# A change to a kernel

A Trainium2 kernel in raw Bass. Each change is traced through the code before it is run; then its result is given, and at the end why.

## The inputs

From the reference program:

~~~python
kernel_name = 'mk_decoder_postln_d1_seqx_r4_ef8fb2'
~~~

The reference program's inputs, by name, type and shape:

~~~text
x: float32 [16, 256, 256]
ctx_1024: float32 [16, 77, 256]
L0_attn_in_w: float32 [512, 256]
L0_attn_in_b: float32 [512]
L0_attn_conv_w: float32 [512, 1, 4]
L0_attn_conv_b: float32 [512]
L0_attn_xp_w: float32 [32, 512]
L0_attn_xp_b: float32 [32]
L0_attn_out_w: float32 [256, 16]
L0_attn_out_b: float32 [256]
L0_xattn_gamma_media: float32 [256]
L0_xattn_beta_media: float32 [256]
L0_xattn_gamma_lat: float32 [256]
L0_xattn_beta_lat: float32 [256]
L0_xattn_Wq: float32 [256, 1024]
L0_xattn_bq: float32 [1024]
L0_xattn_Wkv: float32 [256, 2048]
L0_xattn_bkv: float32 [2048]
L0_xattn_Wo: float32 [1024, 256]
L0_xattn_bo: float32 [256]
L0_ffn_expert_embeddings: float32 [8, 256]
L0_ffn_first_linear: float32 [8, 512, 256]
L0_ffn_second_linear: float32 [8, 256, 512]
~~~

## The kernel

This version passes the check below. Parts that the changes do not touch are left out, as marked.

~~~python
import concourse.bass as bass
from concourse import mybir
from contextlib import ExitStack
class Event:
    def __init__(self, sem):
        self.sem, self.count, self.at = sem, 0, {}
    def post(self, key, n):
        self.count += n
        self.at[key] = self.count
    def __call__(self, key):
        return self.sem, self.at[key]
class Ring:
    def __init__(self, banks):
        self.banks, self.n, self.freed = banks, 0, {}
    def take(self):
        b = self.banks[self.n % len(self.banks)]
        self.n += 1
        waits = []
        if b in self.freed:
            waits.append(self.freed.pop(b))
        self.last = b
        return b, waits
    def free(self, b, wait):
        self.freed[b] = wait
def decoder_block(nc, x, xT, ctx_in, inwT, outwT, wq, wkv, wo, w1T, w2T, small, rows, const, out):
    F32, F32R, BF16, U32 = mybir.dt.float32, mybir.dt.float32r, mybir.dt.bfloat16, mybir.dt.uint32
    ALU, ACT, AX = mybir.AluOpType, mybir.ActivationFunctionType, mybir.AxisListType
    Ident, Copy, Exp, Tanh, Relu = ACT.Identity, ACT.Copy, ACT.Exp, ACT.Tanh, ACT.Relu
    B, S, D, M, H, DH = 16, 256, 256, 77, 8, 128
    N = B * S
# ... lines 31 to 37 stand in the diff
    xt_v = xT.rearrange("(k p) t -> p k t", p=128)
    x_v = x.rearrange("(t p) d -> p t d", p=128)
    out_v = out.rearrange("(t p) d -> p t d", p=128)
    queue = {n: [] for n in ("sync", "tensor", "scalar", "vector", "gpsimd")}
    def put(engine, fn, waits=(), post=None):
        if post is not None:
            ev, key, n = (*post, 1)[:3]
            ev.post(key, n)
            post = (ev.sem, n)
        queue[engine].append((list(waits), fn, post))
    def pe(fn, waits=(), post=None):
        put("tensor", fn, waits, post)
    def act(fn, waits=(), post=None):
        put("scalar", fn, waits, post)
    def dve(fn, waits=(), post=None):
        put("vector", fn, waits, post)
    def pool(fn, waits=(), post=None):
        put("gpsimd", fn, waits, post)
    def sp(fn, waits=(), post=None):
        put("sync", fn, waits, post)
    stack = ExitStack()
    with stack:
        def sb(name, shape, dt=F32):
            return stack.enter_context(nc.sbuf_tensor(name, shape, dt))
        def ev(name):
            return Event(stack.enter_context(nc.semaphore(name)))
        def evs(name, n):
            return [ev(f"{name}{i}") for i in range(n)]
        def dram(name, shape, dt=F32):
            return nc.dram_tensor(name, shape, dt).ap()
        slots_d = dram("slots_d", [E * CAP, ROW])
        acc_d = dram("acc_d", [N + CAP, D])
# ... lines 70 to 76 stand in the diff
        o = 0
        def take(n):
            nonlocal o
            o += n
            return sm[:, o - n:o]
        in_b, conv_b, bq_s, bkv_s, xpb = take(4), take(4), take(8), take(16), take(1)
        conv_w = take(16).rearrange("p (m j) -> p m j", m=4)
        ET = take(16).rearrange("p (k e) -> p k e", k=2)
# ... lines 85 to 91 stand in the diff
        bqs = sb("bqs", [128, 8])
        xpw = sb("xpw", [128, 4, 80])
        owr = sb("owr", [128, D], F32R)
# ... lines 95 to 97 left out
        wo_r = sb("wo_r", [128, 2, 8, D], F32R)
        NST = 4
        stage = [sb(f"stage{i}", [128, 1024]) for i in range(NST)]
        xts = sb("xts", [128, 2, S])
# ... lines 102 to 108 stand in the diff
        at, bb, zb, tb = ab[0:16, 0, :], ab[0:16, 1, :], ab[32:48, 0, :], ab[32:48, 1, :]
        ys = sb("ys", [16, S])
        ysr = sb("ysr", [128, S], F32R)
# ... lines 112 to 121 stand in the diff
        xr = [sb(f"xr{i}", [128, 2, D]) for i in range(3)]
        kvin = [sb(f"kvin{i}", [128, 2, 2, 336], F32R) for i in range(2)]
        q_r = [sb(f"q_r{i}", [128, 2, S], F32R) for i in range(2)]
        k_r = [sb(f"k_r{i}", [128, 2, 336], F32R) for i in range(2)]
        v_r = sb("v_r", [128, 2, 3, 1024], F32R)
        p_s = [sb(f"p_s{i}", [128, 2, 384]) for i in range(2)]
        nmx = [sb(f"nmx{i}", [128, 2]) for i in range(2)]
        ssum = [sb(f"ssum{i}", [128, 2]) for i in range(2)]
# ... lines 130 to 136 stand in the diff
        mx = sb("mx", [128, 2, 8])
        mi = sb("mi", [128, 2, 8], U32)
        rt = sb("rt", [128, 8, 2])
        idf = sb("idf", [128, 2, 2])
        oh = sb("oh", [128, 2, 2, 8])
        ohm = sb("ohm", [128, 2, 8])
        mkb = sb("mkb", [128, 2, 8], BF16)
        mac = [sb(f"mac{i}", [128, 8], BF16) for i in range(2)]
# ... lines 145 to 151 stand in the diff
        ps = stack.enter_context(nc.psum_tensor("ps", [128, 8, 512], F32))
        ring = Ring([3, 4, 5, 6, 7])
        WB = 2
        ld_c = evs("ld_c", 4)
        ld_w = evs("ld_w", NST)
# ... lines 157 to 163 stand in the diff
        def chain(fns, waits=(), post=None):
            for i, fn in enumerate(fns):
                last = i == len(fns) - 1
                p = post if last and post is not None else (vself, vcount[0])
                dve(fn, waits, p)
                waits = [p[0](p[1])]
                vcount[0] += 1
        def chained(fns, waits=(), post=None):
            for i, fn in enumerate(fns):
# ... lines 173 to 188 stand in the diff
        chunks += [wq[k * 128:(k + 1) * 128, :] for k in range(2)]
        chunks += [wkv[k * 128:(k + 1) * 128, c * 1024:(c + 1) * 1024] for c in range(2) for k in range(2)]
        wo_v = wo.rearrange("(h p) n -> p h n", p=128)
# ... lines 192 to 205 left out
        def load_chunk(i):
# ... lines 207 to 210 left out
            sp(lambda e: e.dma_start(dst, src), waits, (ld_w[i % NST], i, 16))
        split_done = {}
        def split_chunk(i, lo, waits=()):
            st, (hi_r, lo_r) = stage[i % NST][:], dest[i]
            s = SCALE if 1 <= i <= 2 else 1.0
            act(lambda e: e.activation(hi_r, st, Copy, scale=s), [ld_w[i % NST](i), *waits], (w_hi, i))
            if lo == "vector":
                dve(lambda e: e.scalar_tensor_tensor(out=lo_r, in0=st, scalar=s, in1=hi_r.bitcast(F32), op0=ALU.mult, op1=ALU.subtract),
                    [w_hi(i)], (w_lo, i))
                split_done[i] = w_lo(i)
            else:
                pool(lambda e: e.tensor_tensor(lo_r, st, hi_r.bitcast(F32), ALU.subtract), [w_hi(i)], (w_lop, i))
                split_done[i] = w_lop(i)
        def load_x(b):
            sp(lambda e: e.dma_start(xb[b % 2], x_v[:, 2 * b:2 * b + 2, :]),
               [kvl_t(b - 2)] if b >= 2 else [], (ld_x[b % 2], b, 16))
            sp(lambda e: e.dma_start(cx[b % 2][:], ctx_in[b]),
# ... lines 228 to 234 stand in the diff
        cn_d, gm1, gm2, kvl_t, kvl_h, kvl_d, kvc_t, kvc_h, kvc_d = (
            ev(n) for n in ("cn_d", "gm1", "gm2", "kvl_t", "kvl_h", "kvl_d", "kvc_t", "kvc_h", "kvc_d"))
        load_chunk(0)
# ... lines 238 to 253 stand in the diff
        for i in range(2):
            pool(lambda e, i=i: e.memset(kvin[i][:].bitcast(F32), 0.0), post=(e_pc, "kvin"))
            pool(lambda e, i=i: e.memset(p_s[i][:, :, NK:384], 0.0), post=(e_pc, "p_s"))
        pool(lambda e: e.memset(v_r[:, :, 2, :].bitcast(F32), 0.0), post=(e_pc, "v_r"))
        dve(lambda e: e.tensor_scalar(cw[:], conv_w, 0.5, None, op0=ALU.mult), [ld_c[0](0)], (e_vc, "cw"))
        dve(lambda e: e.tensor_scalar(cb[:], conv_b, 0.5, None, op0=ALU.mult), post=(e_vc, "cb"))
        dve(lambda e: e.tensor_scalar(xpbh[:], xpb, 0.5, None, op0=ALU.mult), post=(e_vc, "xpbh"))
        dve(lambda e: e.tensor_scalar(bqs[:], bq_s, SCALE, None, op0=ALU.mult), post=(e_vc, "bqs"))
        def late_constants():
            dve(lambda e: e.tensor_copy(xpw[:, :, 0:16], xpw_s[:, :, 0:16]), [e_pc("xpw1")], (e_vc, "xpwa"))
# ... lines 264 to 280 stand in the diff
                    for i in range(2):
                        m = 2 * half + i
                        n = 0
                        for k in range(2):
                            for u, w in SPLIT:
                                last = e.matmul(ps[:, bank, i * S:(i + 1) * S], inw_r[:, w, k, m * 128:(m + 1) * 128],
                                                xt_r[:, u, k, :], start=(n == 0), stop=(n == 5))
                                n += 1
                    return last
                pe(in_proj, waits + [xt_lo(b), split_done[0]], (h_mm, (b, half)))
# ... lines 291 to 319 left out
            bank, waits = ring.take()
            XP = ps[0:80, bank, 0:S]
            def xp_proj(e):
                for m in range(4):
                    last = e.matmul(XP, xpw[:, m, :], z[:, m, :], start=(m == 0), stop=(m == 3))
                return last
            pe(xp_proj, waits + [h_d((b, 1)), e_vc("xpwb")], (xp_mm, b))
# ... lines 327 to 339 left out
            act(lambda e: e.activation(ysr[0:16, :], ys[:], Copy), [ys_d(b)] + ([o_mm(b - 1)] if b else [e_pc("ysr")]))
            act(lambda e: e.activation(ysr[32:48, :], ys[:], Copy), post=(ysh, b))
            yield 4
            dve(lambda e: e.tensor_tensor(ysr[64:80, :], ys[:], ysr[0:16, :].bitcast(F32), ALU.subtract), [ysh(b)], (ysl, b))
            yield 5
            bank_o, waits = ring.take()
            def out_proj(e):
                for t in range(2):
# ... lines 348 to 354 stand in the diff
                dve(lambda e, t=t: e.bn_stats(st1[:, t, :], X[:, t, :]), [r1_d(b)], (vself, ("s1", b, t)))
                yield 1
            dve(lambda e: e.bn_stats(st1[0:M, 2, :], cx[b % 2][:]), [ld_cx[b % 2](b)], (vself, ("s1", b, 2)))
            yield 1
            for t in range(3):
                n = M if t == 2 else 128
# ... lines 361 to 392 stand in the diff
                    last = e.transpose(ps[:, bank_c, k * S:k * S + M], cx[b % 2][:, k * 128:(k + 1) * 128], cst[0:M, 0:M])
                return last
            pe(ctx_t, waits + [gm2(b), ld_c[1](0)], (kvc_t, b))
            C = ps[:, bank_c, :].rearrange("p (k s) -> p k s", k=2)[:, :, 0:M]
            act(lambda e: e.activation(kv[:, 0, :, S:NK], C, Copy), [kvc_t(b)] + ([e_pc("kvin")] if b < 2 else []), (kvc_h, b))
            dve(lambda e: e.tensor_tensor(kv[:, 1, :, S:NK], C, kv[:, 0, :, S:NK].bitcast(F32), ALU.subtract), [kvc_h(b)], (kvc_d, b))
            ring.free(bank_c, kvc_d(b))
            yield 6
            bank_l, waits = ring.take()
            def ln_t(e):
                for k in range(2):
                    for t in range(2):
                        last = e.transpose(ps[:, bank_l, k * S + t * 128:k * S + (t + 1) * 128], X[:, t, k * 128:(k + 1) * 128], ident)
# ... lines 406 to 416 left out
        v_mm, v_h, v_l = ev("v_mm"), ev("v_h"), ev("v_l")
        def project(g, w_r, col, n, dst, bias, mm, hi, lo, weights):
            b = g // H
            kv = kvin[b % 2]
            bank, waits = ring.take()
            Z = ps[:, bank, 0:n]
            def mms(e):
                i = 0
                for k in range(2):
                    for w, u in SPLIT:
                        last = e.matmul(Z, w_r[:, w, k, col:col + 128], kv[:, u, k, 0:n], start=(i == 0), stop=(i == 5))
# ... lines 428 to 440 left out
        def values(b, half, kt):
            n = 128 if kt < 2 else M
            kv = kvin[b % 2]
            bank, waits = ring.take()
            Z = ps[0:n, bank, :]
            c = half * 512
            def mms(e):
                i = 0
                for k in range(2):
                    for w, u in SPLIT:
                        last = e.matmul(Z, kv[:, u, k, kt * 128:kt * 128 + n], wkv_r[:, w, k, 1024 + c:1024 + c + 512], start=(i == 0), stop=(i == 5))
                        i += 1
                return last
# ... lines 454 to 461 stand in the diff
                def mms(e, t=t):
                    i = 0
                    for u, w in SPLIT:
                        last = e.matmul(ps[:, t, 0:NK + 1], q[:, u, t * 128:(t + 1) * 128], k[:, w, 0:NK + 1], start=(i == 0), stop=(i == 2))
                        i += 1
                    return last
                pe(mms, [q_l(g), k_l(g)] + ([p_d((g - 1, t))] if g else []), (s_mm, (g, t)))
            for t in range(2):
                dve(lambda e, t=t: e.tensor_reduce(nmx[g % 2][:, t:t + 1], ps[:, t, 0:NK], AX.X, ALU.max, negate=True),
# ... lines 471 to 478 left out
        def transposes(g, part):
            p, pt = p_s[g % 2], pt_r[g % 2]
            for kts in (((0, 1), (2,))[part],):
                bank, waits = ring.take()
                n = len(kts) * S
                def mms(e, kts=kts, bank=bank):
                    for i, kt in enumerate(kts):
                        for t in range(2):
                            last = e.transpose(ps[:, bank, i * S + t * 128:i * S + (t + 1) * 128], p[:, t, kt * 128:(kt + 1) * 128], ident)
# ... lines 488 to 490 left out
                pe(mms, waits + [pn_d(g), ld_c[1](0)], (t_mm, key))
# ... lines 492 to 495 left out
        def weighted(g):
            b, h = g // H, g % H
            pt, od = pt_r[g % 2], o_r[g % 2]
            bank, waits = ring.take()
            Z = ps[:, bank, 0:S]
            c = h * 128
            bias = bkv_s[:, 8 + h:9 + h]
            def mms(e):
                i = 0
                for kt in range(3):
                    for w, u in SPLIT:
                        last = e.matmul(Z, v_r[:, w, kt, c:c + 128], pt[:, u, kt, :], start=(i == 0), stop=(i == 8))
                        i += 1
                return last
            pe(mms, waits + [t_l((g, 1)), v_l((b, h // 4, 2))], (av_mm, g))
# ... lines 511 to 513 left out
            ring.free(bank, ao_l(g))
        def output(g):
            b, h = g // H, g % H
            od = o_r[g % 2]
            def mms(e):
                for t in range(2):
                    for n, (u, w) in enumerate(SPLIT):
                        last = e.matmul(ps[:, WB, t * D:(t + 1) * D], od[:, u, t * 128:(t + 1) * 128], wo_r[:, w, h, :],
# ... lines 522 to 537 stand in the diff
                yield 1
# ... lines 539 to 557 stand in the diff
            ring.free(bank, x2_c(b))
            yield 6
            bank1, waits = ring.take()
            def logits(e):
                for k in range(2):
                    last = e.matmul(ps[0:8, bank1, 0:S], ET[:, k, :], x2t[:, k, :], start=(k == 0), stop=(k == 1))
                return last
            pe(logits, waits + [x2_c(b)], (dt_mm, b))
            act(lambda e: e.activation(dts[:], ps[0:8, bank1, 0:S], Copy), [dt_mm(b)] + ([dt_t(b - 1)] if b else []), (dt_c, b))
# ... lines 567 to 586 stand in the diff
            act(lambda e: e.activation(ee, dd, Exp), [vself(("d", b))], (e_d, b))
            dve(lambda e: e.tensor_copy(idf[:], mi[:, :, 0:2]), [mi_d(b)], (vself, ("i", b)))
            yield 1
            for r in range(2):
                dve(lambda e, r=r: e.tensor_tensor(oh[:, r, :, :], iota8, idf[:, :, r:r + 1].to_broadcast([128, 2, 8]), ALU.is_equal),
                    [vself(("i", b))], (vself, ("oh", b)))
                yield 1
            yield from chained([lambda e: e.tensor_scalar(ss, ee, 1.0, None, op0=ALU.add),
                                lambda e: e.reciprocal(w1, ss),
# ... lines 596 to 603 left out
            bank3, waits = ring.take()
            cum = ps[:, bank3, 0:16].rearrange("p (t e) -> p t e", t=2)
            def positions(e):
                for t in range(2):
# ... lines 608 to 611 left out
                    last = e.matmul(c, oneb[:], mac[b % 2][:], start=False, stop=True)
                return last
            pe(positions, waits + [mk_d(b)] + ([mc_d(b - 1)] if b else [e_vc("trib"), e_pc("mac")]), (cu_mm, b))
# ... lines 615 to 620 left out
            ring.free(bank3, vself(("r", b)))
            yield 1
            dve(lambda e: e.tensor_tensor(qs[:, 0, :, :], qs[:, 0, :, :], qs[:, 1, :, :], ALU.add), [vself(("r", b))], (vself, ("t", b)))
            yield 1
            dve(lambda e: e.tensor_tensor(oh[:, :, :, :], oh[:, :, :, :], qs[:, 0, :, :].unsqueeze(1).to_broadcast([128, 2, 2, 8]), ALU.mult),
                [vself(("t", b))], (vself, ("u", b)))
            yield 1
            dve(lambda e: e.tensor_reduce(slf[:], oh[:], AX.X, ALU.add), [vself(("u", b))], (vself, ("v", b)))
            yield 1
# ... lines 630 to 645 stand in the diff
                if entry[1] <= 0:
# ... lines 647 to 665 stand in the diff
        for t in range(-LEAD, G + 10):
            b, h = t // H, t % H
            if (t + LEAD) % H == 0 and (t + LEAD) // H < B:
                background.append([phase1((t + LEAD) // H), 0])
# ... lines 670 to 672 left out
                if c + NST - 1 < NW:
                    load_chunk(c + NST - 1)
            if t == -5:
# ... lines 676 to 681 stand in the diff
                    background.append([router((t - 2) // H), 0])
            spread()
            spread()
# ... lines 685 to 697 left out
                if 0 <= t < G:
                    transposes(t, part)
                spread()
# ... lines 701 to 709 stand in the diff
            if t == G - 1:
                for i in range(NW, NW + NST):
                    load_chunk(i)
# ... lines 713 to 719 stand in the diff
        hm = v_r[:].rearrange("p i k n -> p (i k n)")[:, 0:4096].rearrange("p (i m n) -> p i m n", i=2, m=4)
        ym = [z[:].rearrange("p t d -> p t d"), th[:].rearrange("p t d -> p t d")]
        def load_slots(x_):
            waits = [sc_d(B - 1), st_acc(B - 1), st_dump(0)]
            if x_ >= 2:
                waits += [l2_done[x_ - 2], add_d(x_ - 2), xm_t((x_ - 2, 1))]
            sp(lambda e: e.dma_start(xm[x_ % 2], slots_d[x_ * CAP:(x_ + 1) * CAP, :].rearrange("(t p) d -> p t d", p=128)), waits, (ld_m[x_ % 2], x_, 16))
        l2_done = {}
        def expert_split(x_, lo="gpsimd"):
# ... lines 729 to 734 left out
        def expert_in(x_):
            X, xt = xm[x_ % 2], xt_m[x_ % 2]
            for k in range(2):
                bank, waits = ring.take()
                def tr(e, k=k, bank=bank):
                    for t in range(4):
                        last = e.transpose(ps[:, bank, t * 128:(t + 1) * 128], X[:, t, k * 128:(k + 1) * 128], ident)
                    return last
                key = (x_, k)
                pe(tr, waits + [ld_m[x_ % 2](x_)], (xm_t, key))
# ... lines 745 to 747 left out
        def expert_up(x_):
            xt = xt_m[x_ % 2]
            w = MW[x_ % 3][:, 0:2048].rearrange("p (i k n) -> p i k n", i=2, k=2)
            for m in range(4):
                bank, waits = ring.take()
                def mms(e, m=m, bank=bank):
                    i = 0
                    for k in range(2):
                        for u, v in SPLIT:
                            last = e.matmul(ps[:, bank, :], w[:, u, k, m * 128:(m + 1) * 128], xt[:, v, k, :], start=(i == 0), stop=(i == 5))
                            i += 1
                    return last
                key = (x_, m)
                pe(mms, waits + [xm_l((x_, 1)), split_done[NW + 2 * x_]], (l1_mm, key))
                act(lambda e, m=m, bank=bank: e.activation(hm[:, 0, m, :], ps[:, bank, :], Relu), [l1_mm(key)], (hm_h, key))
                dve(lambda e, m=m, bank=bank: e.scalar_tensor_tensor(out=hm[:, 1, m, :], in0=ps[:, bank, :], scalar=0.0, in1=hm[:, 0, m, :].bitcast(F32),
# ... lines 764 to 770 stand in the diff
                def mms(e, half=half, bank=bank):
                    for j in range(2):
                        t = 2 * half + j
                        i = 0
                        for m in range(4):
                            for u, v in SPLIT:
                                last = e.matmul(ps[:, bank, j * D:(j + 1) * D], hm[:, u, m, t * 128:(t + 1) * 128], w[:, v, m, :], start=(i == 0), stop=(i == 11))
                                i += 1
                    return last
                key = (x_, half)
                pe(mms, waits + [hm_l((x_, 3)), split_done[NW + 2 * x_ + 1]], (l2_mm, key))
# ... lines 782 to 789 stand in the diff
                pool(lambda e, t=t: e.indirect_dma_start(acc_d, bass.IndirectOffsetOnAxis(X[:, t, D:D + 1].bitcast(U32), 0), Y[:, t, :], None,
                                                         bounds_check=N + CAP - 1, oob_is_err=True, compute_op=ALU.add),
                     [ym_a((x_, t))] + ([add_d(x_ - 1)] if x_ else []), (add_d, x_, 16))
# ... lines 793 to 797 left out
        for x_ in range(E):
# ... lines 799 to 807 left out
        NF = len(fin)
# ... lines 809 to 831 left out
        def run(engine, name):
            seen = {}
            for waits, fn, post in queue[name]:
                for sem, value in waits:
                    if seen.get(id(sem), 0) < value:
                        engine.wait_ge(sem, value)
                        seen[id(sem)] = value
# ... lines 839 to 849 left out
        def _(e):
            run(e, "scalar")
        @block.vector
        def _(e):
            run(e, "vector")
        @block.gpsimd
        def _(e):
            run(e, "gpsimd")
def kernel(**inputs):
# ... lines 859 to 864 left out
    def columns(v):
        return np.ascontiguousarray(v.reshape(-1, 128).T)
    def two(v, p):
        return np.ascontiguousarray(v.reshape(p, 128, -1).transpose(1, 0, 2).reshape(128, -1))
    xpb = np.zeros((128, 1), f)
    xpb[0:16, 0], xpb[32:48, 0] = a["L0_attn_xp_b"][:16], a["L0_attn_xp_b"][16:]
    eight = np.arange(8, dtype=f)
    tiled = lambda v: np.ascontiguousarray(np.broadcast_to(np.concatenate([v, v]), (128, 16)))
    small = np.concatenate([
# ... lines 874 to 884 stand in the diff
    }
    arrays = {k: np.ascontiguousarray(v) for k, v in arrays.items()}
    nc = bacc.Bacc("TRN2", target_bir_lowering=False, num_devices=1)
    args = [nc.dram_tensor(k, v.shape, mybir.dt.from_np(v.dtype), kind="ExternalInput").ap() for k, v in arrays.items()]
    args.append(nc.dram_tensor("out", (4096, 256), mybir.dt.float32, kind="ExternalOutput").ap())
    decoder_block(nc, *args)
    r = run_bass_kernel_spmd(nc, [arrays], core_ids=[0])
    return np.asarray(r.results[0]["out"]).reshape(16, 256, 256)
~~~

## The check

Each version is built for the chip and then run in the instruction-level simulator with its race detector on. The run must end, and the outputs must be finite and agree with the reference within bounds. A version can fail by a data race, a semaphore race, a deadlock, NaN or inf, wrong values, a read of memory that it has not written, or a refusal by the build. The simulator fills memory that was never written with NaN and refuses most reads of bytes that still belong to an earlier tile. The race detector takes semaphore waits and drains, with what follows from them, as order. Queue order serves between TensorE's matmuls and transposes, except in the row-tile case below; on another engine it does not order a compute instruction's write after an earlier compute instruction's read, whatever the distance. It also counts as data races, when nothing orders them, two engines on one PSUM bank and 32-partition quadrant, reads included; two matmuls from different row tiles of one tiling mode into one bank and quadrant; and two Pool instructions in which different Q7 cores both read or both write the same 16 partitions, the cores being counted from each operand's start partition. A wait on an engine's compute instruction covers its earlier compute instructions. Most reads of SBUF or PSUM bytes last written under another tensor's name are refused, padding included.

## Change 1, to the kernel above

~~~diff
--- before.py
+++ after.py
@@ -31,7 +31,7 @@
     G = B * H
     NK = S + M
     E, CAP = 8, 512
-    ROW = D + 2
+    ROW = D + 4
     SCALE = float(DH) ** -0.5
     EPS = 1e-5
     FAR = 8192.0
@@ -70,7 +70,7 @@
         NSM = small.shape[1]
         sm = sb("sm", [128, NSM])
         cst = sb("cst", [128, 256])
-        rw = sb("rw", [128, 6, D])
+        rw = sb("rw", [128, 5, D])
         ident = cst[:, 0:128]
         trib = sb("trib", [128, 128], BF16)
         oneb = sb("oneb", [128, 128], BF16)
@@ -85,7 +85,7 @@
         xpw_s = take(128).rearrange("p (m n) -> p m n", m=4)
         iota8 = take(16).rearrange("p (t e) -> p t e", t=2)
         ebase = take(16).rearrange("p (t e) -> p t e", t=2)
-        out_b, gl, bl, gm, bm, bo = (rw[:, i, :] for i in range(6))
+        gl, bl, gm, bm, bo = (rw[:, i, :] for i in range(5))
         cw = sb("cw", [128, 4, 4])
         cb = sb("cb", [128, 4])
         xpbh = sb("xpbh", [128, 1])
@@ -102,7 +102,8 @@
         xt_r = sb("xt_r", [128, 2, 2, S], F32R)
         xbt = sb("xbt", [128, 4 * ROW])
         xb = [xbt[:, i * 2 * D:(i + 1) * 2 * D].rearrange("p (t d) -> p t d", t=2) for i in range(2)]
-        hs = sb("hs", [128, 4, S + 3])
+        hst = sb("hst", [128, 4 * ROW])
+        hs = hst[:, 0:4 * (S + 3)].rearrange("p (m s) -> p m s", m=4)
         z = sb("z", [128, 4, S])
         th = sb("th", [128, 4, S])
         ab = sb("ab", [48, 2, S])
@@ -112,10 +113,7 @@
         cx = [sb(f"cx{i}", [M, D]) for i in range(2)]
         st1 = sb("st1", [128, 3, 6])
         mv1 = sb("mv1", [128, 3, 2])
-        nw1 = sb("nw1", [128, 4, 3])
-        st2 = sb("st2", [128, 2, 6])
-        mv2 = sb("mv2", [128, 2, 2])
-        nw2 = sb("nw2", [128, 4, 2])
+        nw1 = sb("nw1", [128, 4, 5])
         st3 = sb("st3", [128, 2, 6])
         mv3 = sb("mv3", [128, 2, 2])
         nw3 = sb("nw3", [128, 4, 2])
@@ -130,7 +128,7 @@
         rec = [sb(f"rec{i}", [128, 2]) for i in range(2)]
         pt_r = [sb(f"pt_r{i}", [128, 2, 3, S], F32R) for i in range(2)]
         o_r = [sb(f"o_r{i}", [128, 2, S], F32R) for i in range(2)]
-        xs = [sb(f"xs{r}", [128, 2, ROW]) for r in range(2)]
+        xs, zs = sb("xs", [128, 2, ROW]), sb("zs", [128, 2, ROW])
         x2t = sb("x2t", [128, 2, S])
         owf = x2t[:, 0, :]
         dts = sb("dts", [8, S])
@@ -145,7 +143,8 @@
         qs = sb("qs", [128, 3, 2, 8])
         slf = sb("slf", [128, 2, 2])
         slu = [sb(f"slu{i}", [128, 2, 2], U32) for i in range(2)]
-        xm = [hs[:].rearrange("p m s -> p (m s)")[:, 0:4 * ROW].rearrange("p (t d) -> p t d", t=4), xbt[:].rearrange("p (t d) -> p t d", t=4)]
+        xm = [hst[:].rearrange("p (t d) -> p t d", t=4), xbt[:].rearrange("p (t d) -> p t d", t=4)]
+        wvs = sb("wvs", [128, 2, 2, 4])
         st4 = sb("st4", [128, 2, 4, 6])
         mv4 = sb("mv4", [128, 4, 2])
         nw4 = [sb(f"nw4{i}", [128, 4, 4]) for i in range(2)]
@@ -157,7 +156,7 @@
         ld_xt, ld_x, ld_cx = ev("ld_xt"), evs("ld_x", 2), evs("ld_cx", 2)
         e_pc, e_vc, e_ac = ev("e_pc"), ev("e_vc"), ev("e_ac")
         w_hi, w_lo, w_lop = ev("w_hi"), ev("w_lo"), ev("w_lop")
-        vself = ev("vself")
+        vself, pself = ev("vself"), ev("pself")
         st_slot, st_dump = ev("st_slot"), ev("st_dump")
         SPLIT = ((0, 0), (0, 1), (1, 0))
         vcount = [0]
@@ -173,16 +172,40 @@
                 chain([fn], waits, post if i == len(fns) - 1 else (vself, ("k", vcount[0])))
                 waits = [vself(("k", vcount[0] - 1))] if i < len(fns) - 1 else []
                 yield 1
+        def newton_ops(nw, n):
+            y, t, v = nw[:, 0, 0:n], nw[:, 2, 0:n], nw[:, 3, 0:n]
+            return y, t, v, lambda e: e.tensor_scalar(y.bitcast(U32), v.bitcast(U32), -0.5, 1597463007.0, op0=ALU.mult, op1=ALU.add)
         def newton(mv, nw, n):
-            y, nm, t, v = nw[:, 0, 0:n], nw[:, 1, 0:n], nw[:, 2, 0:n], nw[:, 3, 0:n]
-            fns = [lambda e: e.tensor_scalar(v, mv[:, 0:n, 1], EPS, None, op0=ALU.add),
-                   lambda e: e.tensor_scalar(y.bitcast(U32), v.bitcast(U32), -0.5, 1597463007.0, op0=ALU.mult, op1=ALU.add)]
+            y, t, v, guess = newton_ops(nw, n)
+            fns = [lambda e: e.tensor_scalar(v, mv[:, 0:n, 1], EPS, None, op0=ALU.add), guess]
             for _ in range(3):
                 fns += [lambda e: e.tensor_tensor(t, y, y, ALU.mult),
                         lambda e: e.scalar_tensor_tensor(out=t, in0=t, scalar=-0.5, in1=v, op0=ALU.mult, op1=ALU.mult),
                         lambda e: e.scalar_tensor_tensor(out=y, in0=t, scalar=1.5, in1=y, op0=ALU.add, op1=ALU.mult)]
-            fns.append(lambda e: e.scalar_tensor_tensor(out=nm, in0=mv[:, 0:n, 0], scalar=-1.0, in1=y, op0=ALU.mult, op1=ALU.mult))
+            fns.append(lambda e: e.scalar_tensor_tensor(out=nw[:, 1, 0:n], in0=mv[:, 0:n, 0], scalar=-1.0, in1=y, op0=ALU.mult, op1=ALU.mult))
             return fns
+        def pool_newton(mv, nw, n, again, waits, post):
+            k = n + 2 if again else n
+            y, t, v, guess = newton_ops(nw, k)
+            fns = [lambda e: e.tensor_scalar(nw[:, 3, 0:n], mv[:, 0:n, 1], EPS, None, op0=ALU.add)]
+            if again:
+                fns.append(lambda e: e.tensor_scalar(nw[:, 3, n:k], mv[:, 0:2, 1], 1.0 + EPS, EPS * EPS, op0=ALU.mult, op1=ALU.add))
+            fns.append(guess)
+            for _ in range(3):
+                fns += [lambda e: e.tensor_tensor(t, y, y, ALU.mult),
+                        lambda e: e.tensor_tensor(t, t, v, ALU.mult),
+                        lambda e: e.tensor_scalar(t, t, -0.5, 1.5, op0=ALU.mult, op1=ALU.add),
+                        lambda e: e.tensor_tensor(y, y, t, ALU.mult)]
+            fns.append(lambda e: e.tensor_scalar(t, y, -1.0, None, op0=ALU.mult))
+            fns.append(lambda e: e.tensor_tensor(nw[:, 1, 0:n], mv[:, 0:n, 0], t[:, 0:n], ALU.mult))
+            if again:
+                fns.append(lambda e: e.tensor_tensor(nw[:, 1, n:k], mv[:, 0:2, 0], t[:, n:k], ALU.mult))
+            for i, fn in enumerate(fns):
+                last = i == len(fns) - 1
+                key = (id(post), post[1], i)
+                pool(fn, waits, post if last else (pself, key))
+                waits = [] if last else [pself(key)]
+                yield 1
         sp(lambda e: e.dma_start(sm[:], small), post=(ld_c[0], 0, 16))
         sp(lambda e: e.dma_start(xts[:], xt_v[:, :, 0:S]), post=(ld_xt, 0, 16))
         chunks = [inwT.rearrange("(k p) n -> p k n", p=128)]
@@ -228,7 +251,7 @@
                [kvc_t(b - 2)] if b >= 2 else [], (ld_cx[b % 2], b, 16))
         def load_xt(b):
             sp(lambda e: e.dma_start(xts[:], xt_v[:, :, b * S:(b + 1) * S]), [xt_lo(b - 1)], (ld_xt, b, 16))
-        xt_hi, xt_lo, xob = ev("xt_hi"), ev("xt_lo"), ev("xob")
+        xt_hi, xt_lo = ev("xt_hi"), ev("xt_lo")
         h_mm, h_ev, cv0, cv, th_d, h1_d, h_d = ev("h_mm"), ev("h_ev"), ev("cv0"), ev("cv"), ev("th_d"), ev("h1_d"), ev("h_d")
         xp_mm, ea, a_d, tb_d, sb_d, b_d, ys_d, ysh, ysl = (ev(n) for n in ("xp_mm", "ea", "a_d", "tb_d", "sb_d", "b_d", "ys_d", "ysh", "ysl"))
         o_mm, r1_d, ln1, x1_d, ln2, lnn_d, gl1, gl2, xr_d = (ev(n) for n in ("o_mm", "r1_d", "ln1", "x1_d", "ln2", "lnn_d", "gl1", "gl2", "xr_d"))
@@ -238,16 +261,17 @@
         sp(lambda e: e.dma_start(cst[:], const), post=(ld_c[1], 0, 16))
         load_x(0)
         load_x(1)
-        sp(lambda e: e.dma_start(rw[:], rows.rearrange("o (r d) -> o r d", r=6).to_broadcast([128, 6, D])), post=(ld_c[2], 0, 16))
+        sp(lambda e: e.dma_start(rw[:], rows.rearrange("o (r d) -> o r d", r=5).to_broadcast([128, 5, D])), post=(ld_c[2], 0, 16))
         pool(lambda e: e.memset(owf, 0.0), post=(e_pc, "owf"))
         for r in range(3):
-            sp(lambda e, r=r: e.dma_start(owf[32 * r:32 * r + 16, :], outwT), [e_pc("owf")], (ld_c[3], r, 16))
+            n = 16 if r == 2 else 17
+            sp(lambda e, r=r, n=n: e.dma_start(owf[32 * r:32 * r + n, :], outwT[0:n, :]), [e_pc("owf")], (ld_c[3], r, 16))
         for i in range(1, NST):
             load_chunk(i)
         pool(lambda e: e.memset(hs[:, :, 0:3], 0.0), post=(e_pc, "hs"))
         pool(lambda e: e.memset(xpw[:], 0.0), post=(e_pc, "xpw"))
         pool(lambda e: e.memset(xpw[:, :, 64:80], 1.0), [e_pc("xpw")], (e_pc, "xpw1"))
-        pool(lambda e: e.memset(ysr[:].bitcast(F32), 0.0), post=(e_pc, "ysr"))
+        pool(lambda e: e.memset(ysr[:].bitcast(F32), 1.0), post=(e_pc, "ysr"))
         pool(lambda e: e.memset(mv1[:], 1.0), post=(e_pc, "mv1"))
         pool(lambda e: e.memset(oneb[:], 1.0), post=(e_pc, "oneb"))
         pool(lambda e: e.memset(mac[0][:], 0.0), post=(e_pc, "mac"))
@@ -264,17 +288,14 @@
             dve(lambda e: e.tensor_copy(xpw[:, :, 32:48], xpw_s[:, :, 16:32]), [], (e_vc, "xpwb"))
             dve(lambda e: e.tensor_copy(trib[:], cst[:, 128:256]), [ld_c[1](0)], (e_vc, "trib"))
             act(lambda e: e.activation(owr[:], owf, Copy), [ld_c[3](2)], (e_ac, "owr"))
-            dve(lambda e: e.tensor_tensor(owr[32:48, :], owf[32:48, :], owr[32:48, :].bitcast(F32), ALU.subtract), [e_ac("owr")], (e_vc, "owr"))
+            dve(lambda e: e.tensor_tensor(owr[32:64, :], owf[32:64, :], owr[32:64, :].bitcast(F32), ALU.subtract), [e_ac("owr")], (e_vc, "owr"))
         def phase1(b):
             X, kv = xb[b % 2], kvin[b % 2]
             act(lambda e: e.activation(xt_r[:, 0, :, :], xts[:], Copy),
                 [ld_xt(b)] + ([h_mm((b - 1, 1))] if b else []), (xt_hi, b))
             lo = pool if b else dve
             lo(lambda e: e.tensor_tensor(xt_r[:, 1, :, :], xts[:], xt_r[:, 0, :, :].bitcast(F32), ALU.subtract), [xt_hi(b)], (xt_lo, b))
-            yield 3
-            pool(lambda e: e.tensor_tensor(X, X, out_b.unsqueeze(1).to_broadcast([128, 2, D]), ALU.add),
-                 [ld_x[b % 2](b), ld_c[2](0)], (xob, b))
-            yield 3
+            yield 5
             for half in range(2):
                 bank, waits = ring.take()
                 def in_proj(e, half=half, bank=bank):
@@ -348,7 +369,7 @@
                     last = e.matmul(ps[:, bank_o, t * D:(t + 1) * D], ysr[0:96, t * 128:(t + 1) * 128], owr[0:96, :], start=True, stop=True)
                 return last
             pe(out_proj, waits + [ysl(b), e_vc("owr")], (o_mm, b))
-            dve(lambda e: e.tensor_tensor(X, ps[:, bank_o, :].rearrange("p (t d) -> p t d", t=2), X, ALU.add), [o_mm(b), xob(b)], (r1_d, b))
+            dve(lambda e: e.tensor_tensor(X, ps[:, bank_o, :].rearrange("p (t d) -> p t d", t=2), X, ALU.add), [o_mm(b), ld_x[b % 2](b)], (r1_d, b))
             ring.free(bank_o, r1_d(b))
             yield 3
             for t in range(2):
@@ -361,32 +382,27 @@
                 dve(lambda e, t=t, n=n: e.bn_aggr(mv1[0:n, t, :], st1[0:n, t, :]), [vself(("s1", b, t))] + ([e_pc("mv1")] if b == 0 else []),
                     (vself, ("a1", b)))
             yield 1
-            yield from chained(newton(mv1, nw1, 3), [vself(("a1", b))] + ([x1_d(b - 1), cn_d(b - 1)] if b else []), (ln1, b))
+            yield from pool_newton(mv1, nw1, 3, True, [vself(("a1", b))] + ([x1_d(b - 1), cn_d(b - 1), lnn_d(b - 1)] if b else []), (ln1, b))
+            yield 2
             for t in range(2):
-                act(lambda e, t=t: e.activation(X[:, t, :], X[:, t, :], Ident, scale=nw1[:, 0, t:t + 1], bias=nw1[:, 1, t:t + 1]), [ln1(b)], (x1_d, b))
+                act(lambda e, t=t: e.activation(xr[b % 3][:, t, :], X[:, t, :], Ident, scale=nw1[:, 0, t:t + 1], bias=nw1[:, 1, t:t + 1]),
+                    [ln1(b)] + ([xs_d(b - 3)] if b >= 3 else []), (x1_d, b))
                 yield 2
             act(lambda e: e.activation(cx[b % 2][:], cx[b % 2][:], Ident, scale=nw1[0:M, 0, 2:3], bias=nw1[0:M, 1, 2:3]), [], (cn_d, b))
-            pool(lambda e: e.tensor_tensor(xr[b % 3][:], X, bo.unsqueeze(1).to_broadcast([128, 2, D]), ALU.add),
-                 [x1_d(b), ld_c[2](0)] + ([xs_d(b - 3)] if b >= 3 else []), (xr_d, b))
-            yield 1
+            yield 2
             for t in range(2):
-                dve(lambda e, t=t: e.bn_stats(st2[:, t, :], X[:, t, :]), [x1_d(b)], (vself, ("s2", b)))
-                yield 1
-            for t in range(2):
-                dve(lambda e, t=t: e.bn_aggr(mv2[:, t, :], st2[:, t, :]), [vself(("s2", b))], (vself, ("a2", b)))
+                act(lambda e, t=t: e.activation(X[:, t, :], X[:, t, :], Ident, scale=nw1[:, 0, 3 + t:4 + t], bias=nw1[:, 1, 3 + t:4 + t]), [x1_d(b)], (lnn_d, b))
+                yield 2
             pool(lambda e: e.tensor_tensor(cx[b % 2][:], cx[b % 2][:], gm[0:M, :], ALU.mult), [cn_d(b), ld_c[2](0)], (gm1, b))
             yield 2
             pool(lambda e: e.tensor_tensor(cx[b % 2][:], cx[b % 2][:], bm[0:M, :], ALU.add), [gm1(b)], (gm2, b))
-            yield from chained(newton(mv2, nw2, 2), [vself(("a2", b))] + ([lnn_d(b - 1)] if b else []), (ln2, b))
-            for t in range(2):
-                act(lambda e, t=t: e.activation(X[:, t, :], X[:, t, :], Ident, scale=nw2[:, 0, t:t + 1], bias=nw2[:, 1, t:t + 1]),
-                    [ln2(b), xr_d(b)], (lnn_d, b))
-                yield 2
-            yield 1
+            yield 2
             pool(lambda e: e.tensor_tensor(X, X, gl.unsqueeze(1).to_broadcast([128, 2, D]), ALU.mult), [lnn_d(b)], (gl1, b))
             yield 4
             pool(lambda e: e.tensor_tensor(X, X, bl.unsqueeze(1).to_broadcast([128, 2, D]), ALU.add), [gl1(b)], (gl2, b))
-            yield 2
+            yield 4
+            pool(lambda e: e.tensor_tensor(xr[b % 3][:], xr[b % 3][:], bo.unsqueeze(1).to_broadcast([128, 2, D]), ALU.add), [x1_d(b)], (xr_d, b))
+            yield 1
             bank_c, waits = ring.take()
             def ctx_t(e):
                 for k in range(2):
@@ -454,8 +470,10 @@
             key = (b, half, kt)
             pe(mms, waits + [kvl_d(b), split_done[5], split_done[6]], (v_mm, key))
             act(lambda e: e.activation(v_r[0:n, 0, kt, c:c + 512], Z, Copy), [v_mm(key)] + ([e_pc("v_r")] if b == 0 else []), (v_h, key))
-            dve(lambda e: e.tensor_tensor(v_r[0:n, 1, kt, c:c + 512], Z, v_r[0:n, 0, kt, c:c + 512].bitcast(F32), ALU.subtract), [v_h(key)], (v_l, key))
-            ring.free(bank, v_l(key))
+            def low():
+                dve(lambda e: e.tensor_tensor(v_r[0:n, 1, kt, c:c + 512], Z, v_r[0:n, 0, kt, c:c + 512].bitcast(F32), ALU.subtract), [v_h(key)], (v_l, key))
+                ring.free(bank, v_l(key))
+            return low
         def scores(g):
             q, k, p = q_r[g % 2], k_r[g % 2], p_s[g % 2]
             for t in range(2):
@@ -522,16 +540,15 @@
                                         start=(h == 0 and t == 0 and n == 0), stop=(h == H - 1 and n == 2), skip_group_check=True)
                 return last
             pe(mms, [ao_l(g)] + ([split_done[7 + h // 4]] if b == 0 else []) + ([r2_d(b - 1)] if b and h == 0 else []), (wo_mm, g))
-        ln3, xs_d, x2_t, x2_c, dt_mm, dt_c, dt_t, mi_d, e_d, w_d, mk_d, mc_1, mc_d, cu_mm, sl_d, id_d, id_v, sc_d = (
-            ev(n) for n in ("ln3", "xs_d", "x2_t", "x2_c", "dt_mm", "dt_c", "dt_t", "mi_d", "e_d", "w_d", "mk_d", "mc_1", "mc_d", "cu_mm", "sl_d", "id_d", "id_v", "sc_d"))
+        ln3, xs_d, x2_t, x2_c, dt_mm, dt_c, dt_t, mi_d, e_d, w_d, mk_d, mc_1, mc_d, cu_mm, sl_d, id_d, id_v, sc_d, dt_d = (
+            ev(n) for n in ("ln3", "xs_d", "x2_t", "x2_c", "dt_mm", "dt_c", "dt_t", "mi_d", "e_d", "w_d", "mk_d", "mc_1", "mc_d", "cu_mm", "sl_d", "id_d", "id_v", "sc_d", "dt_d"))
         st_acc = ev("st_acc")
         def router(b):
             X, r2 = xs, xr[b % 3]
             dve(lambda e: e.tensor_tensor(r2[:], ps[:, WB, :].rearrange("p (t d) -> p t d", t=2), xr[b % 3][:], ALU.add),
                 [wo_mm(8 * b + 7), xr_d(b)], (r2_d, b))
-            for r in range(2):
-                pool(lambda e, r=r: e.iota(X[r][:, :, D:D + 1].bitcast(U32), [[128, 2], [0, 1]], base=b * S, channel_multiplier=1),
-                     [sc_d(b - 1)] if b else [st_slot(E - 1), st_dump(0)], (id_d, b))
+            pool(lambda e: e.iota(X[:, :, D:D + 1].bitcast(U32), [[128, 2], [0, 1]], base=b * S, channel_multiplier=1),
+                 [sc_d(b - 1)] if b else [st_slot(E - 1), st_dump(0)], (id_d, b))
             yield 3
             for t in range(2):
                 dve(lambda e, t=t: e.bn_stats(st3[:, t, :], r2[:, t, :]), [r2_d(b)], (vself, ("s3", b)))
@@ -539,19 +556,20 @@
             for t in range(2):
                 dve(lambda e, t=t: e.bn_aggr(mv3[:, t, :], st3[:, t, :]), [vself(("s3", b))], (vself, ("a3", b)))
             yield 1
-            yield from chained(newton(mv3, nw3, 2), [vself(("a3", b))] + ([xs_d(b - 1)] if b else []), (ln3, b))
-            for r in range(2):
-                for t in range(2):
-                    act(lambda e, t=t, r=r: e.activation(X[r][:, t, 0:D], r2[:, t, :], Ident, scale=nw3[:, 0, t:t + 1], bias=nw3[:, 1, t:t + 1]),
-                        [ln3(b)] + ([sc_d(b - 1), st_acc(b - 1)] if b else [st_slot(E - 1), st_dump(0)]), (xs_d, b))
-                    yield 2
-            yield 1
-            sp(lambda e: e.dma_start(acc_d[b * S:(b + 1) * S, :].rearrange("(t p) d -> p t d", p=128), X[0][:, :, 0:D]), [xs_d(b)], (st_acc, b, 16))
+            w = [vself(("a3", b))] + ([xs_d(b - 1)] if b else [])
+            yield from (pool_newton(mv3, nw3, 2, False, w, (ln3, b)) if b < B - 1 else chained(newton(mv3, nw3, 2), w, (ln3, b)))
+            yield 2
+            for t in range(2):
+                act(lambda e, t=t: e.activation(X[:, t, 0:D], r2[:, t, :], Ident, scale=nw3[:, 0, t:t + 1], bias=nw3[:, 1, t:t + 1]),
+                    [ln3(b)] + ([sc_d(b - 1), st_acc(b - 1)] if b else [st_slot(E - 1), st_dump(0)]), (xs_d, b))
+                yield 2
+            yield 1
+            sp(lambda e: e.dma_start(acc_d[b * S:(b + 1) * S, :].rearrange("(t p) d -> p t d", p=128), X[:, :, 0:D]), [xs_d(b)], (st_acc, b, 16))
             bank, waits = ring.take()
             def x2_tr(e):
                 for k in range(2):
                     for t in range(2):
-                        last = e.transpose(ps[:, bank, k * S + t * 128:k * S + (t + 1) * 128], X[0][:, t, k * 128:(k + 1) * 128], ident)
+                        last = e.transpose(ps[:, bank, k * S + t * 128:k * S + (t + 1) * 128], X[:, t, k * 128:(k + 1) * 128], ident)
                 return last
             pe(x2_tr, waits + [xs_d(b)], (x2_t, b))
             act(lambda e: e.activation(x2t[:].rearrange("p k s -> p (k s)"), ps[:, bank, :], Copy), [x2_t(b)] + ([dt_mm(b - 1)] if b else []), (x2_c, b))
@@ -567,20 +585,21 @@
             ring.free(bank1, dt_c(b))
             yield 6
             bank2, waits = ring.take()
-            dot = ps[:, bank2, 0:16].rearrange("p (t e) -> p t e", t=2)
+            dot, dotp = qs[:, 2, :, :], ps[:, bank2, 0:16].rearrange("p (t e) -> p t e", t=2)
             def logits_t(e):
                 for t in range(2):
                     last = e.transpose(ps[:, bank2, t * 8:t * 8 + 8], dts[:, t * 128:(t + 1) * 128], cst[0:8, 0:8])
                 return last
             pe(logits_t, waits + [dt_c(b)], (dt_t, b))
-            yield 2
+            dve(lambda e: e.tensor_copy(dot, dotp), [dt_t(b)], (dt_d, b))
+            ring.free(bank2, dt_d(b))
+            yield 1
             for t in range(2):
-                dve(lambda e, t=t: e.max(mx[:, t, :], dot[:, t, :]), [dt_t(b)], (vself, ("m", b, t)))
+                dve(lambda e, t=t: e.max(mx[:, t, :], dot[:, t, :]), [dt_d(b)], (vself, ("m", b, t)))
                 yield 1
             for t in range(2):
                 dve(lambda e, t=t: e.max_index(mi[:, t, :], mx[:, t, :], dot[:, t, :]), [vself(("m", b, t))], (mi_d, b))
                 yield 1
-            ring.free(bank2, mi_d(b))
             dd, ee, ss, w1, w2, off, on = (rt[:, i, :] for i in range(7))
             dve(lambda e: e.tensor_tensor(dd, mx[:, :, 1], mx[:, :, 0], ALU.subtract), [], (vself, ("d", b)))
             yield 1
@@ -630,16 +649,16 @@
             dve(lambda e: e.tensor_tensor(slf[:, 1, :], slf[:, 1, :], off, ALU.add), [vself(("v", b))], (vself, ("x", b)))
             yield 1
             dve(lambda e: e.tensor_copy(slu[b % 2][:], slf[:]), [vself(("x", b))] + ([sc_d(b - 2)] if b >= 2 else []), (sl_d, b))
-            dve(lambda e: e.tensor_copy(X[0][:, :, D + 1], w1), post=(vself, ("y", b)))
-            dve(lambda e: e.tensor_copy(X[1][:, :, D + 1], w2), post=(id_v, b))
-            yield 1
+            for i, w in enumerate((w1, w2, idf[:, :, 0])):
+                dve(lambda e, i=i, w=w: e.tensor_copy(X[:, :, D + 1 + i], w), [], (id_v, b))
+                yield 1
             for r in range(2):
                 for t in range(2):
-                    pool(lambda e, r=r, t=t: e.indirect_dma_start(slots_d, bass.IndirectOffsetOnAxis(slu[b % 2][:, r, t:t + 1], 0), X[r][:, t, :], None,
+                    pool(lambda e, r=r, t=t: e.indirect_dma_start(slots_d, bass.IndirectOffsetOnAxis(slu[b % 2][:, r, t:t + 1], 0), X[:, t, :], None,
                                                                   bounds_check=E * CAP - 1, oob_is_err=False),
                          [sl_d(b), id_v(b), id_d(b), xs_d(b), st_slot(E - 1)], (sc_d, b, 16))
                     yield 3
-        background = []
+        background, later = [], []
         def spread():
             for entry in list(background):
                 entry[1] -= 1
@@ -647,19 +666,20 @@
                     entry[1] = next(entry[0], None)
                     if entry[1] is None:
                         background.remove(entry)
+        empty = (xs, zs)
         for r in range(2):
-            pool(lambda e, r=r: e.memset(xs[r][:], 0.0), post=(e_pc, "xs"))
+            pool(lambda e, r=r: e.memset(empty[r][:], 0.0), post=(e_pc, "xs"))
         for r in range(2):
-            pool(lambda e, r=r: e.iota(xs[r][:, :, D:D + 1].bitcast(U32), [[128, 2], [0, 1]], base=N + r * 256, channel_multiplier=1),
+            pool(lambda e, r=r: e.iota(empty[r][:, :, D:D + 1].bitcast(U32), [[128, 2], [0, 1]], base=N + r * 256, channel_multiplier=1),
                  [e_pc("xs")], (e_pc, "xsi"))
         def empty_slots():
             for r in range(2):
                 for i in range(E):
                     lo = i * CAP + r * 256
-                    sp(lambda e, r=r, lo=lo: e.dma_start(slots_d[lo:lo + 256, :].rearrange("(t p) d -> p t d", p=128), xs[r][:]),
+                    sp(lambda e, r=r, lo=lo: e.dma_start(slots_d[lo:lo + 256, :].rearrange("(t p) d -> p t d", p=128), empty[r][:]),
                        [e_pc("xsi")], (st_slot, i, 16))
                 lo = N + r * 256
-                sp(lambda e, r=r, lo=lo: e.dma_start(acc_d[lo:lo + 256, :].rearrange("(t p) d -> p t d", p=128), xs[r][:, :, 0:D]), [], (st_dump, 0, 16))
+                sp(lambda e, r=r, lo=lo: e.dma_start(acc_d[lo:lo + 256, :].rearrange("(t p) d -> p t d", p=128), empty[r][:, :, 0:D]), [], (st_dump, 0, 16))
         LEAD = 13
         split_at = {c - 12: c for c in range(1, NW)}
         split_chunk(0, "vector")
@@ -676,6 +696,8 @@
                 empty_slots()
             if 0 <= t + 1 < G:
                 scores(t + 1)
+            if later:
+                later.pop()()
             if 0 <= t - 2 < G:
                 output(t - 2)
                 if (t - 2) % H == H - 1:
@@ -701,9 +723,9 @@
             spread()
             spread()
             if h in (1, 2, 3) and 0 <= b < B:
-                values(b, 1, h - 1)
+                later.append(values(b, 1, h - 1))
             if h in (5, 6, 7) and 0 <= b + 1 < B:
-                values(b + 1, 0, h - 5)
+                later.append(values(b + 1, 0, h - 5))
             spread()
             spread()
             spread()
@@ -713,7 +735,7 @@
         while background:
             spread()
         ym_d, xm_t, xm_h, xm_l, l1_mm, hm_h, hm_l, l2_mm = (ev(n) for n in ("ym_d", "xm_t", "xm_h", "xm_l", "l1_mm", "hm_h", "hm_l", "l2_mm"))
-        ym_a = ev("ym_a")
+        ym_a, wv_d = ev("ym_a"), ev("wv_d")
         ld_m = evs("ld_m", 2)
         add_d = ev("add_d")
         xt_m = [v_r[:].rearrange("p i k n -> p (i k n)")[:, 4096:6144].rearrange("p (i k n) -> p i k n", i=2, k=2), inw_r]
@@ -764,7 +786,11 @@
                                                                      op0=ALU.max, op1=ALU.subtract), [hm_h(key)], (hm_l, key))
                 ring.free(bank, hm_l(key))
         def expert_down(x_):
-            X, Y = xm[x_ % 2], ym[x_ % 2]
+            X, Y, wv = xm[x_ % 2], ym[x_ % 2], wvs[:, x_ % 2, :, :]
+            for i, op in enumerate((ALU.is_equal, ALU.not_equal)):
+                dve(lambda e, i=i, op=op: e.scalar_tensor_tensor(out=wv[:, i, :], in0=X[:, :, D + 3], scalar=float(x_), in1=X[:, :, D + 1 + i], op0=op, op1=ALU.mult),
+                    [ld_m[x_ % 2](x_)], (vself, ("e", x_)))
+            dve(lambda e: e.tensor_tensor(wv[:, 0, :], wv[:, 0, :], wv[:, 1, :], ALU.add), [vself(("e", x_))], (wv_d, x_))
             w = MW[x_ % 3][:, 2048:4096].rearrange("p (i k n) -> p i k n", i=2, k=4)
             for half in range(2):
                 bank, waits = ring.take()
@@ -782,8 +808,8 @@
                 back = [add_d(x_ - 2)] if x_ >= 2 else []
                 for j in range(2):
                     t = 2 * half + j
-                    act(lambda e, t=t, j=j, bank=bank: e.activation(Y[:, t, :], ps[:, bank, j * D:(j + 1) * D], Copy, scale=X[:, t, D + 1:D + 2]),
-                        [l2_mm(key)] + back, (ym_a, (x_, t)))
+                    act(lambda e, t=t, j=j, bank=bank: e.activation(Y[:, t, :], ps[:, bank, j * D:(j + 1) * D], Copy, scale=wv[:, 0, t:t + 1]),
+                        [l2_mm(key), wv_d(x_)] + back, (ym_a, (x_, t)))
                 ring.free(bank, ym_a((x_, 2 * half + 1)))
             l2_done[x_] = ym_a((x_, 3))
             for t in range(4):
@@ -874,11 +900,11 @@
         columns(a["L0_attn_in_b"]), columns(a["L0_attn_conv_b"]), columns(a["L0_xattn_bq"]), columns(a["L0_xattn_bkv"]), xpb,
         two(a["L0_attn_conv_w"].reshape(512, 4), 4), two(a["L0_ffn_expert_embeddings"].T, 2), two(a["L0_attn_xp_w"].T, 4),
         tiled(eight), tiled(eight * 512 - 1)], axis=1)
-    rows = np.concatenate([a[k].reshape(1, 256) for k in ("L0_attn_out_b", "L0_xattn_gamma_lat", "L0_xattn_beta_lat", "L0_xattn_gamma_media",
+    rows = np.concatenate([a[k].reshape(1, 256) for k in ("L0_xattn_gamma_lat", "L0_xattn_beta_lat", "L0_xattn_gamma_media",
                                                           "L0_xattn_beta_media", "L0_xattn_bo")], axis=1)
     const = np.concatenate([np.eye(128, dtype=f), np.triu(np.ones((128, 128), f))], axis=1)
     arrays = {
-        "x": x, "xT": x.T, "ctx_in": a["ctx_1024"], "inwT": a["L0_attn_in_w"].T, "outwT": a["L0_attn_out_w"].T,
+        "x": x, "xT": x.T, "ctx_in": a["ctx_1024"], "inwT": a["L0_attn_in_w"].T, "outwT": np.concatenate([a["L0_attn_out_w"].T, a["L0_attn_out_b"].reshape(1, 256)], axis=0),
         "wq": a["L0_xattn_Wq"], "wkv": a["L0_xattn_Wkv"], "wo": a["L0_xattn_Wo"],
         "w1T": a["L0_ffn_first_linear"].transpose(0, 2, 1), "w2T": a["L0_ffn_second_linear"].transpose(0, 2, 1),
         "small": small, "rows": rows, "const": const,
~~~

### Trace

1. The hunks in order.
- `ROW` goes from 258 to 260.
- `rw` drops `out_b` and has 5 rows.
- `hs` becomes a view of the new `hst`.
- `nw1` widens to 5 columns; `st2`, `mv2` and `nw2` go.
- `xs` becomes one record buffer, and `zs` is a second one for empty slots.
- `wvs` and `pself` are new; `newton` is split and `pool_newton` added.
- `outwT` gains a bias row, `ysr` is filled with 1.0, and `owr[32:64]` is subtracted.
- `phase1` loses the `xob` add and the second statistics pass.
- `values` returns `low`, which is popped in the next trip.
- `router` uses one `X`, a Pool Newton, and `dot` copied into `qs[:, 2]`.
- `expert_down` picks the weight from column D+3.
- The host arrays follow.

2. Space. `rw` falls by 1024 B per partition, `xbt` grows by 32 B and `hst` by 16 B, and `wvs` takes 64 B. `zs` replaces the second `xs`. Use shrinks. `hs` covers 4·259 = 1036 of `hst`'s 1040 columns, and `xm[0]` views the same tensor, so the name stays one.

3. Bias in the out projection. `owf` is zeroed, then rows 0..16, 32..48 and 64..79 are loaded. `owr[32:64]` becomes the low part, with row 48 the low part of the bias. Partitions 32..63 start legally at 32. `ysr` rows 16..31, 48..63 and 80..95 hold 1.0. Against them only rows 16 and 48 of `owr` are non-zero, so the product gains bias high plus bias low exactly once. The first ACT write of `ysr` waits `e_pc("ysr")`.

4. Does `r1_d` still see X loaded? `xob` carried `ld_x[b % 2](b)`; `r1_d` now waits it directly. The wait `ld_c[2](0)` that went with `xob` is on `gm1`, which precedes `gl1`, `gl2` and the `bo` add on the Pool queue.

5. The merged norm. With variance s, the first output has variance s/(s+EPS). The combined scale is therefore 1/sqrt(s(1+EPS)+EPS²), which is what `1.0 + EPS, EPS * EPS` forms in columns 3 and 4. The bias is −mean·y. The original X is read twice: first into `xr`, then in place with wait `x1_d(b)`. That wait is the second post of the key, so both reads of X are finished. `xr[b % 3]` is overwritten after `xs_d(b - 3)`, whose ACT instructions were the last readers.

6. `pool_newton` on Pool. Every instruction waits `pself` of the one before it, and all operands start at partition 0, so each core stays on its own 16 partitions. The Trainium skill says consecutive Pool instructions are no barrier; these waits supply one. The U32 guess is ordinary elementwise work, which the skill places in fp32 (it names an all-integer tensor add as exact integer, and the guess is a `tensor_scalar`), as on VectorE. The operands are SBUF. The fns number 1+1+1+12+1+2 = 18 for `nw1` and 1+1+12+1+1 = 16 for `nw3`.

7. Can DVE overwrite `mv1` while Pool reads it for b−1? The `bn_aggr` of b names no Pool event. Earlier on DVE, however, `kvc_d(b-1)` waits `kvc_h`, which follows `kvc_t`, `gm2`, `gm1`, `cn_d` and `ln1(b-1)`, the last Pool read. The same chain orders `st1`. `phase1` changes from 6+12+4+28 = 50 steps in its altered parts to 5+18+2+4+19 = 48, so emission does not slip. For `mv3` the wait is `dt_d(b-1)`, reached through `xs_d(b-1)` from `ln3(b-1)`. `nw1` itself is guarded by `x1_d`, `cn_d` and `lnn_d` of b−1.

8. `ln3` has two posting engines: Pool for b = 0..14 (values 1..15), DVE for b = 15 (value 16). Could the DVE post satisfy ACT's wait for 15? The DVE chain first waits `xs_d(14)`, which follows ACT's wait on `ln3(14)`. No.

9. Deferred `low`. At t=8b+1, `values(b,1,0)` takes a ring bank whose `free` is recorded only in trip t+1. Until then a take of that bank would carry no wait, and it needs five more takes. Between them lie three `spread()` calls and `scores`, which uses banks 0 and 1. A generator makes at most one take per step and most steps sleep, so five do not fit. The append at t=123 is popped at t=124; none remain. `v_l((b,0,2))` is posted early in t=8b, before transposes of that trip. On DVE, `low` sits behind reduces that wait PE work not depending on `v_l`, so no cycle forms.

10. `dot` in `qs[:, 2]`. `dt_d` waits `dt_t`, and bank2 is freed by `dt_d`, its only reader. Old readers of `qs` from b−1 are covered, since `dt_t(b)` descends from the wait on `("a3", b)`, a later DVE post. The first uses of `qs` after `cu_mm` are in left-out lines; `cu_mm` follows `mk_d`, behind the `mi_d` wait.

11. Router emission. The altered parts add 2 (Newton and writes), −1 and +2 steps, so `sc_d(b)` is posted three steps later. `router(b+1)` asks for `sc_d(b)` eight trips on. The printed lines hold 2+2+2+3 = 9 spreads per trip, and lines 685–697 are left out, so the margin cannot be formed. The printed lines do not show a miss.

12. Records. Columns D+1, D+2 and D+3 get w1, w2 and the first index; `id_v(b)` is the third post. These DVE writes to X follow ACT's wait on `sc_d(b - 1)` and `st_acc(b - 1)`. Both scatters read the same X. In the expert, `(e==x)*w1 + (e!=x)*w2` selects properly; empty slots hold zeros from the memsets of `xs` and `zs`, giving 0. At b=0 the writes wait `st_slot(E-1)` and `st_dump(0)`.

13. `wvs[:, x_ % 2]` is rewritten at x_ after `ld_m(x_)`, whose DMA waited `l2_done[x_-2]`, the last ACT reader. The in-place add waits both `("e", x_)` posts, and ACT waits `wv_d(x_)`.

14. Weighing. No certain fault emerges. The riskiest new accesses are Pool's reads of `mv1`, closed by the `kvc_d(b-1)` chain, and the late ring free, closed by the few takes in three spreads. The unknown spread margin of the router keeps some doubt. The forecast is a pass.

Verdict before the run: it passes the check (chance of passing: 77 in 100).

### Result

The version passed the check.

## Why change 1 passed

A near version failed with a data race:

~~~text
RaceCondition: Serialization hazard (Pool instruction with Q7 core 4 writing SBUF partitions 64-79 then Pool instruction with Q7 core 0 writing SBUF partitions 64-79): the earlier instruction is Pool instruction #8 and engine Pool is only synchronized with Pool instructions through #7 when the current instruction issues; two Q7 cores both reading, or both writing, the same 16 SBUF partitions at the same time can corrupt data and hang the Pool engine (seen on trn2 hardware). Make the Pool engine wait for the earlier instruction's completion before it issues the current one.
Earlier instruction:
[cut]
~~~

From that version to this one:

~~~diff
--- before.py
+++ after.py
@@ -265,5 +265,6 @@
         pool(lambda e: e.memset(owf, 0.0), post=(e_pc, "owf"))
         for r in range(3):
-            sp(lambda e, r=r: e.dma_start(owf[32 * r:32 * r + 17, :], outwT), [e_pc("owf")], (ld_c[3], r, 16))
+            n = 16 if r == 2 else 17
+            sp(lambda e, r=r, n=n: e.dma_start(owf[32 * r:32 * r + n, :], outwT[0:n, :]), [e_pc("owf")], (ld_c[3], r, 16))
         for i in range(1, NST):
             load_chunk(i)
@@ -271,6 +272,5 @@
         pool(lambda e: e.memset(xpw[:], 0.0), post=(e_pc, "xpw"))
         pool(lambda e: e.memset(xpw[:, :, 64:80], 1.0), [e_pc("xpw")], (e_pc, "xpw1"))
-        pool(lambda e: e.memset(ysr[0:64, :].bitcast(F32), 1.0), post=(e_pc, "ysr"))
-        pool(lambda e: e.memset(ysr[64:128, :].bitcast(F32), 0.0), post=(e_pc, "ysr"))
+        pool(lambda e: e.memset(ysr[:].bitcast(F32), 1.0), post=(e_pc, "ysr"))
         pool(lambda e: e.memset(mv1[:], 1.0), post=(e_pc, "mv1"))
         pool(lambda e: e.memset(oneb[:], 1.0), post=(e_pc, "oneb"))
@@ -289,5 +289,5 @@
             dve(lambda e: e.tensor_copy(trib[:], cst[:, 128:256]), [ld_c[1](0)], (e_vc, "trib"))
             act(lambda e: e.activation(owr[:], owf, Copy), [ld_c[3](2)], (e_ac, "owr"))
-            dve(lambda e: e.tensor_tensor(owr[32:48, :], owf[32:48, :], owr[32:48, :].bitcast(F32), ALU.subtract), [e_ac("owr")], (e_vc, "owr"))
+            dve(lambda e: e.tensor_tensor(owr[32:64, :], owf[32:64, :], owr[32:64, :].bitcast(F32), ALU.subtract), [e_ac("owr")], (e_vc, "owr"))
         def phase1(b):
             X, kv = xb[b % 2], kvin[b % 2]
~~~

The place most easily broken is the fill that gives `ysr` its constant rows for the bias. This version writes it with one instruction from partition 0, `memset(ysr[:].bitcast(F32), 1.0)`, as the kernel before it did with 0.0, so core 4 writes partitions 64-79 in it and in its full-height Pool neighbours alike.

The near version split it and added `memset(ysr[64:128, :].bitcast(F32), 0.0)`. Cores are counted from the operand's start, so there core 0 writes partitions 64-79. `memset(ysr[0:64, :].bitcast(F32), 1.0)` reaches only partitions 0-63, so it is not the earlier party. That is likely `memset(xpw[:, :, 64:80], 1.0)` as instruction #8: its own wait on `e_pc("xpw")` fits synchronisation through #7, and no wait stands between it and the later write. The rule is the message's, and the check states it too; the two need not touch the same bytes.

A single fill leaves 1.0 in `ysr` row 80. `n = 16 if r == 2 else 17` keeps the bias out of `owf` row 80, so that row contributes zero.

On a chip. No chip run of this version is shown, and a pass in the simulator leaves that open.

The trace in hindsight. The forecast was right. The trace did not test what the near version shows: step 3 checked the values and the wait on `e_pc("ysr")`, but not the start partition of the Pool fill. Step 6 applied the start-partition test to `pool_newton` alone. Recounts agree: 50 against 48 delays in step 7, 18 and 16 operations in step 6, and three later steps in step 11. The pass settles, for the simulator, the doubts on the ring's late free and the router margin. Steps 10 and 11 rested on left-out lines: the later use of `qs`, and nine spreads, which need the unprinted `part` loop to run twice. Step 9 rested partly on an estimate of takes.

To carry over. When a Pool fill is split or moved by partition, count its Q7 cores from the new start partition and compare them with the neighbouring Pool instructions that no wait separates, even where they write other tensors.
